# A change to a kernel

A Trainium2 kernel in raw Bass. Each change is traced through the code before it is run; then its result is given, and at the end why.

## The inputs

From the reference program:

~~~python
kernel_name = 'mk_gnn_preln_d2_gnn_r32_5f2463'
~~~

The reference program's inputs, by name, type and shape:

~~~text
x: float32 [3125, 128]
src: int32 [103125]
dst: int32 [103125]
edge_weight: float32 [103125]
L0_gnn_W_S_w: float32 [128, 128]
L0_gnn_W_S_b: float32 [128]
L0_gnn_W_N_w: float32 [128, 128]
L0_gnn_W_N_b: float32 [128]
L1_gnn_Wq: float32 [128, 128]
L1_gnn_bq: float32 [128]
L1_gnn_Wk: float32 [128, 128]
L1_gnn_bk: float32 [128]
L1_gnn_Wv: float32 [128, 128]
L1_gnn_bv: float32 [128]
L1_gnn_Ws: float32 [128, 128]
L1_gnn_bs: float32 [128]
~~~

## The kernel

This version passes the check below. Parts that the changes do not touch are left out, as marked.

~~~python
from contextlib import ExitStack
import numpy as np
import concourse.bass as bass
from concourse import mybir
ALU = mybir.AluOpType
ACT = mybir.ActivationFunctionType
AX = mybir.AxisListType.X
F32 = mybir.dt.float32
BF16 = mybir.dt.bfloat16
I32 = mybir.dt.int32
P = 128
N = 3125
D = 128
E = 103125
NT = -(-N // P)
NP = NT * P
# ... lines 17 to 27 left out
QN = 32
# ... lines 29 to 31 left out
KEYS = 2 * NT
# ... lines 33 to 36 left out
assert EC * P == EP and NQ % 2 == 0 and GP * KEYS <= 512 and 2 * SLOTS == P
BIG = 2.0 ** 100
SMALL = 2.0 ** 60
HC = 5
NC = NT // HC
CW = HC * P
CA = 3 * P
# ... lines 44 to 54 stand in the diff
FH = FD // 2
def build_gnn(nc, x, dst, dst_next, dst_rows, samples, src, edge_weight, ids, consts, slow_iota,
              ws_t, wn_t, wq, wk, wv, wskip, b_s, b_n, bq, bk, bv, b_skip, out):
    outer = ExitStack()
    with outer:
        def sem(name):
            return outer.enter_context(nc.semaphore(name))
        def sb(stack, name, shape, dt=F32):
            return stack.enter_context(nc.sbuf_tensor(name, shape, dt))
        records = nc.dram_tensor("records", (EP + TAIL, REC), BF16).ap()
        gt = nc.dram_tensor("gt", (NT, P, NT, P), F32).ap()
        wt = nc.dram_tensor("wt", (NT, P, NT, P), F32).ap()
        bank = [outer.enter_context(nc.psum_tensor(f"bank{i}", [P, 2, 512], F32)) for i in range(4)]
        def ps(i):
# ... lines 69 to 75 stand in the diff
        bcol = sb(outer, "bcol", [P, 4])
        brow = sb(outer, "brow", [P, 3, D])
        ident = sb(outer, "ident", [P, P])
        ident_b = sb(outer, "ident_b", [P, P], BF16)
        ones = sb(outer, "ones", [P, P])
        mean = sb(outer, "mean", [P, NT])
        rstd = sb(outer, "rstd", [P, NT])
        flag = sb(outer, "flag", [1, 1], I32)
# ... lines 84 to 89 stand in the diff
            sem(n) for n in ("s_samp", "s_dst", "s_src", "s_w", "s_const", "s_x", "s_wts"))
        v_step = sem("v_step")
        s_ewx = sem("s_ewx")
# ... lines 93 to 103 left out
        s_init = sem("s_init")
# ... lines 105 to 108 left out
        s_tp = sem("s_tp")
        s_hT = sem("s_hT")
        s_hn = sem("s_hn")
# ... lines 112 to 118 stand in the diff
        s1 = ExitStack()
        win_stack = ExitStack()
        xt = sb(win_stack, "xt", [P, FIELDS, NB * P], BF16)
# ... lines 122 to 177 left out
        fs_load, fs_exp, fs_cvt, fs_num, fs_oh, fs_used, fs_mm, fs_ev, fs_st, fs_free = (
            sem(n) for n in ("fs_load", "fs_exp", "fs_cvt", "fs_num", "fs_oh", "fs_used", "fs_mm", "fs_ev", "fs_st", "fs_free"))
        s3 = ExitStack()
        wload = sb(s3, "wload", [P, NL, LB, CW])
        wsb = sb(s3, "wsb", [P, 5, CW])
        s3.close()
        wl = [sem(f"wl{k}") for k in range(NL)]
        turned = sem("turned")
        wevac_a = sem("wevac_a")
        wevac_v = sem("wevac_v")
        l0_mm = sem("l0_mm")
        agg_ready = sem("agg_ready")
        agg_out = sem("agg_out")
# ... lines 191 to 215 stand in the diff
            return win4[:, :, 0:SLOTS, cell].rearrange("p (b s) e -> p b s e", s=2)
        @block.sync
        def _(sp):
            sp.dma_start(samp_i[:], samples.to_broadcast([P, NCH])).then_inc(s_samp, 16)
# ... lines 220 to 227 left out
            sp.dma_start(xs[:, 0:NT - 1, :], x[0:full, :].rearrange("(t p) f -> p t f", p=P)).then_inc(s_x, 16)
            sp.dma_start(xs[0:N - full, NT - 1, :], x[full:N, :]).then_inc(s_x, 16)
            for i, w in enumerate((ws_t, wn_t, wq, wk, wv, wskip)):
                sp.dma_start(wts[:, i, :], w).then_inc(s_wts, 16)
            for i, b in enumerate((b_s, bq, bk)):
                sp.dma_start(bcol[:, i:i + 1], b.rearrange("(p a) -> p a", a=1)).then_inc(s_wts, 16)
            for i, b in enumerate((b_n, bv, b_skip)):
                sp.dma_start(brow[:, i, :], b.rearrange("(a f) -> a f", a=1).to_broadcast([P, D])).then_inc(s_wts, 16)
            sp.wait_ge(s_rec, 1)
            sp.dma_start(records[0:EP, :].rearrange("(p c) f -> p c f", p=P), rec[:]).then_inc(s_recst, 16)
# ... lines 238 to 245 stand in the diff
            end_stage(sp, 1)
            with sp.If(slow):
# ... lines 248 to 252 left out
                with sp.Fori(0, NF) as c:
                    with sp.Fori(0, NT) as h:
                        sp.wait_ge(fs_ev, (c * NT + h) * 4 + 8)
                        for table, k in ((gt, 0), (wt, 1)):
# ... lines 257 to 260 left out
                        sp.sem_inc(fs_free, 1)
# ... lines 262 to 274 left out
            end_stage(sp, 2)
            with sp.Fori(0, NC) as c:
                first_tile = sp.snap(c * HC)
                for k in range(NL):
                    sp.wait_ge(turned, c * NT + LB * (k + 1))
                    sp.dma_start(
                        wload[:, k, :, :],
# ... lines 282 to 309 stand in the diff
            pool.memset(ones[:], 1.0).then_inc(s_init, 1)
# ... lines 311 to 316 stand in the diff
                pool.indirect_dma_start(chunk[:, k, :], None, dst_rows,
                                        bass.IndirectOffsetOnAxis(first_i[:, k:k + 1], 0)).then_inc(s_chunk, 16)
            pool.wait_ge(s_start, 1)
            pool.wait_ge(s_recst, 32)
            for k in range(NW):
                pool.indirect_dma_start(win[:, k, :], None, records,
                                        bass.IndirectOffsetOnAxis(start_i[:, k:k + 1], 0)).then_inc(s_win, 16)
# ... lines 324 to 326 left out
            end_stage(pool, 1)
            with pool.If(slow):
                pass
            with pool.Else():
                with pool.Fori(0, NQ // 2) as i:
                    for u in range(2):
                        pool.wait_ge(onehot, (i * 2 + u) * 4 + 2)
                        pool.tensor_tensor(oh_key[:, u, 3, :, :], oh_key[:, u, 0, :, :],
                                           xt[:, F_W + 2:F_W + 3, bass.ds((i * 2 + u) * QN, QN)].to_broadcast([P, KEYS, QN]),
# ... lines 336 to 356 stand in the diff
                for n, (a, k) in enumerate(TG):
                    act.wait_ge(s_tp, first_count + n + 1)
                    nc.scalar.activation(hT[:, a * P:(a + k) * P], ps(n % 2)[:, 0:k * P], ACT.Relu).then_inc(s_hT, 1)
            relu_turned(0)
            for b in range(NB):
                act.wait_ge(s_xt, b + 1)
                nc.scalar.copy(xt[:, :, b * P:(b + 1) * P],
# ... lines 364 to 367 left out
            end_stage(act, 1)
            with act.If(slow):
                act.wait_ge(fs_load, 64)
                nc.scalar.activation(f_w[:], f_w[:], ACT.Exp, scale=-1.0).then_inc(fs_exp, 1)
                with act.Fori(0, NF) as c:
                    with act.Fori(0, NT) as h:
                        act.wait_ge(fs_mm, c * NT + h + 1)
                        act.wait_ge(fs_free, c * NT + h + 1)
                        for a in range(2):
                            nc.scalar.activation(f_g[:, 0, a * FH:(a + 1) * FH], ps(a)[:, 0:FH], ACT.Identity,
                                                 bias=-SMALL, scale=BIG).then_inc(fs_ev, 1)
                            nc.scalar.copy(f_g[:, 1, a * FH:(a + 1) * FH], ps(2 + a)[:, 0:FH]).then_inc(fs_ev, 1)
            with act.Else():
                def evacuate(i, v):
                    if not (isinstance(i, int) and i == 0):
                        act.wait_ge(st[v], i * 32)
                    for u in range(2):
                        for g in range(NG):
                            act.wait_ge(groups, 2 * NG + ((i * 2 + v) * 2 + u) * NG + g + 1)
                            def place(buf):
                                half = buf[:, v, :, u * 2 * QN:(u + 1) * 2 * QN].rearrange("p h (s n) -> p n s h", s=2)
# ... lines 389 to 391 left out
                            nc.scalar.activation(place(gst), pairs(g % 2), ACT.Identity, bias=-SMALL,
                                                 scale=BIG).then_inc(evacs, 1)
# ... lines 394 to 401 left out
            with act.Fori(0, NC) as c:
                for b in range(NT):
                    act.wait_ge(turned, NT + c * NT + b + 1)
                    act.wait_ge(l0_mm, c * NT + b + 1)
                    nc.scalar.copy(wsb[:, b % 5, CA:CW], ps(2 * (b % 2) + 1)[:, 0:CW - CA]).then_inc(wevac_a, 1)
                act.wait_ge(agg_ready, c + 1)
                nc.scalar.activation(kT[:, bass.ds(c * CW, CA)], ps(4)[:, 0:CA], ACT.Relu,
                                     bias=bcol[:, 0:1]).then_inc(agg_out, 1)
                nc.scalar.activation(kT[:, bass.ds(c * CW + CA, CW - CA)], ps(5)[:, 0:CW - CA], ACT.Relu,
                                     bias=bcol[:, 0:1]).then_inc(agg_out, 1)
            act.wait_ge(s_var, 2)
            nc.scalar.activation(rstd[:], rstd[:], ACT.Sqrt, bias=eps_col[:, 0:1], scale=1.0 / D).then_inc(s_std, 1)
            relu_turned(len(TG))
            act.wait_ge(s_qb, 1)
            for n, (a, k) in enumerate(TG):
                act.wait_ge(s_kq, 2 * n + 1)
                nc.scalar.activation(kT[:, a * P:(a + k) * P], ps(2)[:, 0:k * P], ACT.Identity,
                                     bias=bcol[:, 2:3]).then_inc(s_kqev, 1)
                act.wait_ge(s_kq, 2 * n + 2)
# ... lines 421 to 450 stand in the diff
            def step(ins):
                ins.then_inc(v_step, 1)
# ... lines 453 to 458 left out
            for k in range(NW):
                step(V.tensor_scalar(junk[:, k % 2, 0:NCH], samp_f[:], nid[:, k:k + 1], 0.0, ALU.is_lt, ALU.add,
                                     accum_out=cnt[:, k:k + 1]))
# ... lines 462 to 468 stand in the diff
            dve.wait_ge(s_src, 16)
            step(V.tensor_scalar(t_i[:], src_i[:], P - 1, None, ALU.bitwise_and))
            step(V.tensor_copy(rec[:, :, R_LO], t_i[:]))
            step(V.tensor_scalar(t_i[:], src_i[:], 7, None, ALU.arith_shift_right))
            step(V.tensor_scalar(rec[:, :, R_HI], t_i[:], 1.0, None, ALU.add))
            dve.wait_ge(s_ewx, 1)
            step(V.tensor_copy(rec[:, :, R_W], w_in[:]))
            step(V.tensor_tensor(t_f[:], w_in[:], rec[:, :, R_W], ALU.subtract))
            step(V.tensor_copy(rec[:, :, R_W + 1], t_f[:]))
            step(V.tensor_tensor(t_f[:], t_f[:], rec[:, :, R_W + 1], ALU.subtract))
            V.tensor_copy(rec[:, :, R_W + 2], t_f[:]).then_inc(s_rec, 1)
            def layernorm(k):
# ... lines 481 to 484 left out
                V.tensor_reduce(rstd[:], qt3, AX, ALU.add).then_inc(s_var, 1)
                dve.wait_ge(s_std, k)
                step(V.reciprocal(mean[:], rstd[:]))
                V.tensor_tensor(kt3, kt3, mean[:].unsqueeze(2).to_broadcast([P, NT, D]), ALU.mult).then_inc(s_xn, 1)
# ... lines 489 to 495 left out
            for k in range(NW):
                step(V.tensor_scalar(junk[:, k % 2, 0:CHUNK], chunk_f[:, k, :], nid[:, k:k + 1], 0.0, ALU.is_lt, ALU.add,
                                     accum_out=cnt2[:, k:k + 1]))
            step(V.scalar_tensor_tensor(out=start_f[:], in0=first[:], scalar=float(CHUNK), in1=cnt2[:],
                                        op0=ALU.mult, op1=ALU.add))
            V.tensor_copy(start_i[:], start_f[:]).then_inc(s_start, 1)
            V.tensor_copy(lo_tab[:], ctab[:, 0:P].unsqueeze(2).to_broadcast([P, P, QN])).then_inc(s_tab, 1)
            V.tensor_copy(key_tab[:], ctab[:, 2 * P:2 * P + KEYS].unsqueeze(2).to_broadcast([P, KEYS, QN])).then_inc(s_tab, 1)
# ... lines 504 to 510 stand in the diff
                                 ALU.is_equal))
            step(V.tensor_tensor(over[:], win32[:, :, SLOTS, 0], nid[:], ALU.is_equal))
            step(V.tensor_reduce(bad[:, 1:2], over[:], AX, ALU.add))
            V.tensor_reduce(badsum[:], bad[:], AX, ALU.add).then_inc(s_bad, 1)
            V.tensor_tensor(xin_field(F_KEY), win_field(R_HI), valid[:].rearrange("p (b s) e -> p b s e", s=2),
                            ALU.mult).then_inc(s_xin, 1)
# ... lines 517 to 547 left out
            with dve.Else():
                with dve.Fori(0, NQ // 2) as i:
                    for u in range(2):
# ... lines 551 to 557 left out
                        for w in range(2):
                            V.tensor_tensor(oh_key[:, u, 1 + w, :, :], oh_key[:, u, 0, :, :], along(F_W + w, KEYS),
                                            ALU.mult).then_inc(onehot, 1)
            end_stage(dve, 2)
            with dve.Fori(0, NC) as c:
                for b in range(NT):
                    dve.wait_ge(turned, NT + c * NT + b + 1)
                    dve.wait_ge(l0_mm, c * NT + b + 1)
                    V.tensor_copy(wsb[:, b % 5, 0:CA], ps(2 * (b % 2))[:, 0:CA]).then_inc(wevac_v, 1)
            for n, (a, k) in enumerate(TG):
                dve.wait_ge(s_r0, n + 1)
                V.tensor_tensor(xs[:, a:a + k, :], xs[:, a:a + k, :],
                                ps(6 + n % 2)[:, 0:k * D].rearrange("p (t f) -> p t f", f=D), ALU.add).then_inc(s_x1, 1)
            dve.wait_ge(s_x1, len(TG))
            step(V.tensor_scalar(bcol[:, 3:4], bcol[:, 1:2], float(D) ** -0.5, None, ALU.mult))
            layernorm(2)
# ... lines 574 to 659 stand in the diff
            def turn_rows(first_count, src3, done, banks, free):
                for n, (a, k) in enumerate(TG):
                    if n >= 2:
                        pe.wait_ge(free, first_count + n - 1)
                    for j in range(k):
                        ins = T.transpose(ps(banks + n % 2)[:, j * P:(j + 1) * P], src3[:, a + j, :], ident[:])
                    ins.then_inc(done, 1)
# ... lines 667 to 669 left out
            for n, (a, k) in enumerate(TG):
# ... lines 671 to 673 left out
                for j in range(k):
                    ins = T.matmul(ps(2 + n % 2)[:, j * D:(j + 1) * D], hT[:, (a + j) * P:(a + j + 1) * P], wts[:, WN_, :],
# ... lines 676 to 682 stand in the diff
                if b >= 2:
                    pe.wait_ge(s_xtev, b - 1)
                for f in range(FIELDS):
                    ins = T.transpose(ps(4 + b % 2).bitcast(BF16)[:, f * P:(f + 1) * P], xin[:, b, f, :], ident_b[:])
                ins.then_inc(s_xt, 1)
            pe.wait_ge(s_flag, 1)
            slow = pe.value_load(flag[0:1, 0:1], min_val=0, max_val=1)
            end_stage(pe, 1)
            with pe.If(slow):
                def edge_column(first, tiles_before=None):
                    pe.wait_ge(fs_oh, 3)
                    pe.sem_clear(fs_oh)
                    if first:
                        pe.wait_ge(fs_ev, tiles_before * 4 + 4)
                    for k in range(2):
                        for a in range(2):
                            ins = T.matmul(ps(2 * k + a)[:, 0:FH], f_oh[:], f_od[:, k, a * FH:(a + 1) * FH], start=first,
# ... lines 700 to 707 left out
            with pe.Else():
                with pe.Fori(0, NQ // 2) as i:
                    for u in range(2):
# ... lines 711 to 713 left out
                        for g in range(NG):
                            pe.wait_ge(evacs, (q * NG + g) * 2 + 2)
                            for j in range(GP):
# ... lines 717 to 721 left out
                                ins = T.matmul(ps(g % 2)[:, j * KEYS:(j + 1) * KEYS], lo, oh_key[:, u, 0, :, p],
                                               start=True, stop=True)
                            ins.then_inc(groups, 1)
            end_stage(pe, 2)
            with pe.Fori(0, NC) as c:
                def turn(b):
# ... lines 728 to 730 left out
                    for s in (wevac_a, wevac_v):
                        pe.wait_ge(s, c * NT + max(b, 1))
                    for h in range(HC):
                        to = ps(2 * (b % 2))[:, h * P:(h + 1) * P] if h < 3 else ps(2 * (b % 2) + 1)[:, (h - 3) * P:(h - 2) * P]
                        ins = T.transpose(to, wload[:, k, b % LB, h * P:(h + 1) * P], ident[:])
                    ins.then_inc(turned, 1)
# ... lines 737 to 744 stand in the diff
                    if b + 1 < NT:
                        turn(b + 1)
                    if b == 0:
                        pe.wait_ge(agg_out, c * 2 + 2)
                    product(b)
                T.matmul(ps(4)[:, 0:CA], wts[:, WS_, :], hT[:, bass.ds(c * CW, CA)], start=False, stop=True)
                T.matmul(ps(5)[:, 0:CW - CA], wts[:, WS_, :], hT[:, bass.ds(c * CW + CA, CW - CA)], start=False,
                         stop=True).then_inc(agg_ready, 1)
            pe.wait_ge(agg_out, 2 + 2 * NC)
# ... lines 754 to 756 left out
            pe.wait_ge(s_hT, 2 * len(TG))
            for n, (a, k) in enumerate(TG):
                if n >= 1:
                    pe.wait_ge(s_kqev, 2 * n - 1)
                T.matmul(ps(2)[:, 0:k * P], wts[:, WK_, :], hT[:, a * P:(a + k) * P], start=True, stop=True).then_inc(s_kq, 1)
                if n >= 1:
                    pe.wait_ge(s_kqev, 2 * n)
                T.matmul(ps(3)[:, 0:k * P], wts[:, WQ_, :], hT[:, a * P:(a + k) * P], start=True, stop=True).then_inc(s_kq, 1)
                if n >= 2:
                    pe.wait_ge(s_vev, n - 1)
                for j in range(k):
# ... lines 768 to 832 stand in the diff
           L1_gnn_Wk, L1_gnn_bk, L1_gnn_Wv, L1_gnn_bv, L1_gnn_Ws, L1_gnn_bs):
    import concourse.bacc as bacc
# ... lines 835 to 865 left out
    res = run_bass_kernel_spmd(nc, [{f"in_{k}": v for k, v in arrays.items()}], core_ids=[0])
    return res.results[0]["out_0"]
~~~

## The check

Each version is built for the chip and then run in the instruction-level simulator with its race detector on. The run must end, and the outputs must be finite and agree with the reference within bounds. A version can fail by a data race, a semaphore race, a deadlock, NaN or inf, wrong values, a read of memory that it has not written, or a refusal by the build. The simulator fills memory that was never written with NaN and refuses most reads of bytes that still belong to an earlier tile.

## Change 1, to the kernel above

~~~diff
--- before.py
+++ after.py
@@ -44,11 +44,13 @@
 LB = 5
 NL = NT // LB
 assert NC * HC == NT and NL * LB == NT
-SB = 320
-NS = NP // SB
-SG = -(-NT // 2)
-assert NS * SB == NP and 2 * SB == 5 * P and NS % 2 == 0
-MT = [(0, P), (P, P), (2 * P, SB - 2 * P)]
+SG = [(0, 7), (7, 6), (13, 6), (19, 6)]
+NSG = len(SG)
+RING = 4
+LOOP_FROM, LOOPS = 3, (NT - 4) // RING
+LOOP_TO = LOOP_FROM + LOOPS * RING
+STEPS = NT + 3
+assert sum(n for _, n in SG) == NT and NSG % 2 == 0 and LOOP_TO < NT
 TG = [(a, min(4, NT - a)) for a in range(0, NT, 4)]
 FD = 640
 NF = NP // FD
@@ -69,7 +71,7 @@
             return bank[i // 2][:, i % 2, :]
         xs = sb(outer, "xs", [P, NT, D])
         hT = sb(outer, "hT", [P, NP])
-        hv = sb(outer, "hv", [P, NT, D])
+        hv = sb(outer, "hv", [P, NT, D + 1])
         kT = sb(outer, "kT", [P, NP])
         qT = sb(outer, "qT", [P, NP])
         wts = sb(outer, "wts", [P, 6, D])
@@ -84,6 +86,7 @@
         eps_col = sb(outer, "eps_col", [P, 1])
         WS_, WN_, WQ_, WK_, WV_, WX_ = range(6)
         kt3 = kT[:].rearrange("p (t f) -> p t f", t=NT)
+        hT3 = hT[:].rearrange("p (t f) -> p t f", t=NT)
         qt3 = qT[:].rearrange("p (t f) -> p t f", t=NT)
         stage_end = sem("stage_end")
         s_samp, s_dst, s_src, s_w, s_const, s_x, s_wts = (
@@ -112,7 +115,8 @@
         s_hnev = sem("s_hnev")
         s_xt = sem("s_xt")
         s_xtev = sem("s_xtev")
-        stage = [0]
+        s_skip = sem("s_skip")
+        s_skipev = sem("s_skipev")
         def end_stage(eng, k):
             eng.drain().then_inc(stage_end, 1)
             eng.wait_ge(stage_end, 5 * k)
@@ -191,25 +195,30 @@
         s_r0, s_x1, s_kq, s_kqev, s_v, s_vev, s_qb = (
             sem(n) for n in ("s_r0", "s_x1", "s_kq", "s_kqev", "s_v", "s_vev", "s_qb"))
         s4 = ExitStack()
-        gl_sb = sb(s4, "gl_sb", [P, 2, NT, SB])
-        sm = sb(s4, "sm", [P, 2, NT, SB])
-        mx = sb(s4, "mx", [P, SB])
-        mcol = sb(s4, "mcol", [P, 3])
-        diag = sb(s4, "diag", [P, 3, P])
-        mbc = sb(s4, "mbc", [P, 2, SB])
+        gl_sb = sb(s4, "gl_sb", [P, RING, NT * P])
+        sm = sb(s4, "sm", [P, RING, NT * P])
+        mx = sb(s4, "mx", [P, P])
+        mcol = sb(s4, "mcol", [P, 1])
+        diag = sb(s4, "diag", [P, P])
+        mbc = sb(s4, "mbc", [P, 2, P])
+        rden = sb(s4, "rden", [P, 2, 1])
+        pre = sb(s4, "pre", [P, 2, D])
+        pos = sb(s4, "pos", [P, 2, D])
+        neg = sb(s4, "neg", [P, 2, D])
+        res = sb(s4, "res", [P, 2, D])
         s4.close()
-        s5 = ExitStack()
-        fin = sb(s5, "fin", [P, len(TG), 3, 4 * D])
-        s5.close()
-        gl = [sem("gl0"), sem("gl1")]
+        gl = [sem(f"gl{k}") for k in range(RING)]
         s_ready, masked, mx_ready, mt_ready, m_ready, dg_ready, mb_ready, mbc_ready = (
             sem(n) for n in ("s_ready", "masked", "mx_ready", "mt_ready", "m_ready", "dg_ready", "mb_ready", "mbc_ready"))
-        sub_done, exp_done, p_done, num_ready, denp_ready, den_ready, rd_ready, out_done = (
-            sem(n) for n in ("sub_done", "exp_done", "p_done", "num_ready", "denp_ready", "den_ready", "rd_ready", "out_done"))
-        f_mm, f_ev, f_exp, f_fin, f_st = (sem(n) for n in ("f_mm", "f_ev", "f_exp", "f_fin", "f_st"))
-        denp = mx
-        rden = diag[:].rearrange("p a b -> p (a b)")[:, 0:SB]
+        sub_done, exp_done, p_done, num_ready, rd_ready, pre_ready = (
+            sem(n) for n in ("sub_done", "exp_done", "p_done", "num_ready", "rd_ready", "pre_ready"))
+        pos_ready, pos_step, elu_exp, out_ready = (sem(n) for n in ("pos_ready", "pos_step", "elu_exp", "out_ready"))
+        out_st = [sem("out_st0"), sem("out_st1")]
         block = outer.enter_context(nc.Block())
+        def score_bank(g):
+            return bank[g % 2][:].rearrange("p a b -> p (a b)")
+        def live(t):
+            return not isinstance(t, int) or 0 <= t < NT
         def xin_field(f):
             return xin[:, :, f, :].rearrange("p b (s e) -> p b s e", s=2)
         def win_field(cell):
@@ -238,8 +247,9 @@
             sp.dma_start(records[EP:EP + TAIL, :], rpad[:].bitcast(BF16)).then_inc(s_recst, 16)
             sp.wait_ge(s_recst, 32)
             for s, n in ((groups, 2 * NG), (evacs, 4), (turned, NT), (l0_mm, 5), (masked, 2),
-                         (wevac_a, 1), (wevac_v, 1), (agg_out, 2), (num_ready, 1), (out_done, 1),
-                         (sub_done, SG), (p_done, 2 * SG), (fs_used, 1), (fs_ev, 4), (fs_free, 1)):
+                         (wevac_a, 1), (wevac_v, 1), (agg_out, 2), (num_ready, RING), (mbc_ready, 1),
+                         (sub_done, 2 * NSG), (p_done, RING * NSG), (pre_ready, 2), (out_ready, 2),
+                         (out_st[0], 16), (out_st[1], 16), (fs_used, 1), (fs_ev, 4), (fs_free, 1)):
                 sp.sem_inc(s, n)
             sp.wait_ge(s_flag, 1)
             slow = sp.value_load(flag[0:1, 0:1], min_val=0, max_val=1)
@@ -282,28 +292,27 @@
                         wt[LB * k:LB * (k + 1), :, bass.ds(first_tile, HC), :].rearrange("b p h n -> p b (h n)"),
                     ).then_inc(wl[k], 16)
             end_stage(sp, 3)
-            half = P // 2
-            pieces = (((0, 0, P), (1, 0, P), (2, 0, half)), ((2, half, half), (3, 0, P), (4, 0, P)))
-            def load_g(i, u):
-                tiles = [sp.snap(i * 5 + b) for b, _, _ in pieces[u]]
-                sp.wait_ge(p_done, (i * 2 + u + 1) * SG)
-                at = 0
-                for tile, (_, n0, n) in zip(tiles, pieces[u]):
-                    sp.dma_start(gl_sb[:, u, :, at:at + n],
-                                 gt[bass.ds(tile, 1), :, :, n0:n0 + n].rearrange("b p h n -> (b p) h n")).then_inc(gl[u], 16)
-                    at += n
-            with sp.Fori(0, NS // 2) as i:
-                load_g(i, 0)
-                load_g(i, 1)
-            end_stage(sp, 4)
-            for n, (a, k) in enumerate(TG):
-                sp.wait_ge(f_fin, n + 1)
-                if a + k < NT:
-                    sp.dma_start(out[a * P:(a + k) * P, :].rearrange("(t p) f -> p t f", p=P),
-                                 fin[:, n, 2, :].rearrange("p (t f) -> p t f", f=D)).then_inc(f_st, 16)
+            def load_g(t, v):
+                tile = t if isinstance(t, int) else sp.snap(t)
+                sp.wait_ge(p_done, (t + 1) * NSG)
+                sp.dma_start(gl_sb[:, v, :], gt[bass.ds(tile, 1), :, :, :].rearrange("b p h n -> (b p) (h n)")).then_inc(gl[v], 16)
+            def store_rows(t, u):
+                sp.wait_ge(out_ready, 2 + t + 1)
+                if isinstance(t, int):
+                    rows = min(P, N - t * P)
+                    sp.dma_start(out[t * P:t * P + rows, :], res[0:rows, u, :]).then_inc(out_st[u], 16)
                 else:
-                    sp.dma_start(out[a * P:N, :], fin[0:N - a * P, n, 2, 0:D]).then_inc(f_st, 16)
-            sp.wait_ge(f_st, 16 * len(TG))
+                    sp.dma_start(out[bass.ds(sp.snap(t * P), P), :], res[:, u, :]).then_inc(out_st[u], 16)
+            for t in range(RING + 1):
+                load_g(t, t % RING)
+            with sp.Fori(0, (NT - 5) // RING) as i:
+                for k in range(RING):
+                    load_g(i * RING + k + 5, (k + 5) % RING)
+                    store_rows(i * RING + k, k % 2)
+            for t in range((NT - 5) // RING * RING, NT):
+                store_rows(t, t % 2)
+            sp.wait_ge(out_st[0], 16 + 16 * (-(-NT // 2)))
+            sp.wait_ge(out_st[1], 16 + 16 * (NT // 2))
         @block.gpsimd
         def _(pool):
             pool.memset(xs[:, NT - 1, :], 0.0).then_inc(s_x0, 1)
@@ -311,6 +320,7 @@
             pool.memset(rpad[:, 0:1], float(PAD_NODE)).then_inc(s_init, 1)
             pool.memset(rpad[:, 1:REC // 2], 0.0).then_inc(s_init, 1)
             pool.memset(rec32[:, :, 3], 0.0).then_inc(s_init, 1)
+            pool.memset(hv[:, :, D:D + 1], 1.0).then_inc(s_init, 1)
             pool.memset(eps_col[:], EPS).then_inc(s_init, 1)
             pool.wait_ge(s_idx, 1)
             for k in range(NW):
@@ -336,21 +346,37 @@
                                            ALU.mult).then_inc(part3, 1)
             end_stage(pool, 2)
             end_stage(pool, 3)
-            def subtract_max(sbk, u):
-                pool.wait_ge(mbc_ready, sbk + 1)
-                for g in range(SG):
-                    n = min(2, NT - 2 * g)
-                    pool.tensor_tensor(sm[:, u, 2 * g:2 * g + n, :], sm[:, u, 2 * g:2 * g + n, :],
-                                       mbc[:, u:u + 1, :].to_broadcast([P, n, SB]), ALU.subtract).then_inc(sub_done, 1)
-            with pool.Fori(0, NS // 2) as i:
-                subtract_max(i * 2, 0)
-                subtract_max(i * 2 + 1, 1)
-            end_stage(pool, 4)
+            def subtract_max(t, v):
+                pool.wait_ge(mbc_ready, 1 + t + 1)
+                for a, n in SG:
+                    part = sm[:, v, a * P:(a + n) * P].rearrange("p (h d) -> p h d", d=P)
+                    pool.tensor_tensor(part, part, mbc[:, v % 2:v % 2 + 1, :].to_broadcast([P, n, P]),
+                                       ALU.subtract).then_inc(sub_done, 1)
+            def elu_rows(t, u, uses):
+                pool.wait_ge(pos_ready, t + 1)
+                pool.wait_ge(out_st[u], 16 * uses + 16)
+                pool.tensor_tensor(res[:, u, :], pos[:, u, :],
+                                   xs[:, bass.ds(t, 1), :].rearrange("p t f -> p (t f)"), ALU.add).then_inc(pos_step, 1)
+                pool.wait_ge(pos_step, t + 1)
+                pool.wait_ge(elu_exp, 3 * t + 3)
+                pool.tensor_tensor(res[:, u, :], res[:, u, :], neg[:, u, :], ALU.add).then_inc(out_ready, 1)
+            def pool_step(t, v, uses):
+                if live(t - 1):
+                    subtract_max(t - 1, (v - 1) % RING)
+                if live(t - 3):
+                    elu_rows(t - 3, (v - 3) % 2, uses)
+            for t in range(LOOP_FROM):
+                pool_step(t, t % RING, 0)
+            with pool.Fori(0, LOOPS) as i:
+                for k in range(RING):
+                    pool_step(i * RING + LOOP_FROM + k, (LOOP_FROM + k) % RING, i * (RING // 2) + (LOOP_FROM + k - 3) // 2)
+            for t in range(LOOP_TO, STEPS):
+                pool_step(t, t % RING, (t - 3) // 2)
         @block.scalar
         def _(act):
             act.wait_ge(s_w, 16)
             nc.scalar.activation(w_in[:], w_in[:], ACT.Exp, scale=-1.0).then_inc(s_ewx, 1)
-            act.wait_ge(s_init, 5)
+            act.wait_ge(s_init, 6)
             act.wait_ge(s_var, 1)
             nc.scalar.activation(rstd[:], rstd[:], ACT.Sqrt, bias=eps_col[:, 0:1], scale=1.0 / D).then_inc(s_std, 1)
             def relu_turned(first_count):
@@ -421,30 +447,33 @@
                 nc.scalar.activation(qT[:, a * P:(a + k) * P], ps(3)[:, 0:k * P], ACT.Identity,
                                      bias=bcol[:, 3:4], scale=float(D) ** -0.5).then_inc(s_kqev, 1)
             end_stage(act, 3)
-            def spread(sbk, u):
-                act.wait_ge(mb_ready, sbk + 1)
-                if not (isinstance(sbk, int) and sbk == 0):
-                    act.wait_ge(sub_done, sbk * SG)
-                nc.scalar.copy(mbc[:, u, :], ps(7)[:, 0:SB]).then_inc(mbc_ready, 1)
-            def exps(sbk, u):
-                for g in range(SG):
-                    n = min(2, NT - 2 * g)
-                    act.wait_ge(sub_done, SG + sbk * SG + g + 1)
-                    nc.scalar.activation(sm[:, u, 2 * g:2 * g + n, :], sm[:, u, 2 * g:2 * g + n, :],
-                                         ACT.Exp).then_inc(exp_done, 1)
-            spread(0, 0)
-            with act.Fori(0, NS // 2 - 1) as i:
-                exps(i * 2, 0)
-                spread(i * 2 + 1, 1)
-                exps(i * 2 + 1, 1)
-                spread(i * 2 + 2, 0)
-            exps(NS - 2, 0)
-            spread(NS - 1, 1)
-            exps(NS - 1, 1)
-            end_stage(act, 4)
-            for n, (a, k) in enumerate(TG):
-                act.wait_ge(f_ev, 4 * n + 2)
-                nc.scalar.activation(fin[:, n, 1, 0:k * D], fin[:, n, 1, 0:k * D], ACT.Exp).then_inc(f_exp, 1)
+            def act_step(t, v):
+                if live(t - 1):
+                    w, s = (v - 1) % RING, t - 1
+                    act.wait_ge(mb_ready, s + 1)
+                    act.wait_ge(sub_done, s * NSG + NSG)
+                    nc.scalar.copy(mbc[:, w % 2, :], ps(7)[:, 0:P]).then_inc(mbc_ready, 1)
+                    for g, (a, n) in enumerate(SG):
+                        act.wait_ge(sub_done, 2 * NSG + s * NSG + g + 1)
+                        part = sm[:, w, a * P:(a + n) * P]
+                        nc.scalar.activation(part, part, ACT.Exp).then_inc(exp_done, 1)
+                if live(t - 3):
+                    d, part = t - 3, neg[:, (v - 3) % 2, :]
+                    act.wait_ge(pre_ready, 2 + d + 1)
+                    act.wait_ge(out_ready, d + 1)
+                    nc.scalar.activation(part, pre[:, (v - 3) % 2, :], ACT.Relu, scale=-1.0).then_inc(elu_exp, 1)
+                    nc.scalar.activation(pos[:, (v - 3) % 2, :], pre[:, (v - 3) % 2, :], ACT.Relu).then_inc(pos_ready, 1)
+                    act.wait_ge(elu_exp, 3 * d + 1)
+                    nc.scalar.activation(part, part, ACT.Exp, scale=-1.0).then_inc(elu_exp, 1)
+                    act.wait_ge(elu_exp, 3 * d + 2)
+                    nc.scalar.activation(part, part, ACT.Identity, bias=-1.0).then_inc(elu_exp, 1)
+            for t in range(LOOP_FROM):
+                act_step(t, t % RING)
+            with act.Fori(0, LOOPS) as i:
+                for k in range(RING):
+                    act_step(i * RING + LOOP_FROM + k, (LOOP_FROM + k) % RING)
+            for t in range(LOOP_TO, STEPS):
+                act_step(t, t % RING)
         @block.vector
         def _(dve):
             steps = [0]
@@ -462,7 +491,7 @@
             step(V.tensor_scalar(first[:], cnt[:], -1.0, 0.0, ALU.add, ALU.max))
             V.tensor_copy(first_i[:], first[:]).then_inc(s_idx, 1)
             dve.wait_ge(s_dst, 32)
-            dve.wait_ge(s_init, 5)
+            dve.wait_ge(s_init, 6)
             step(V.tensor_copy(rec32[:, :, 0], dst_i[:]))
             step(V.tensor_tensor(t_f[:], dstn_i[:], dst_i[:], ALU.is_lt))
             step(V.tensor_reduce(bad[:, 0:1], t_f[:], AX, ALU.add))
@@ -504,7 +533,7 @@
             dve.wait_ge(s_wts, 16 * 12)
             for n, (a, k) in enumerate(TG):
                 dve.wait_ge(s_hn, n + 1)
-                V.tensor_tensor(hv[:, a:a + k, :], ps(2 + n % 2)[:, 0:k * D].rearrange("p (t f) -> p t f", f=D),
+                V.tensor_tensor(hv[:, a:a + k, 0:D], ps(2 + n % 2)[:, 0:k * D].rearrange("p (t f) -> p t f", f=D),
                                 brow[:, 0:1, :].to_broadcast([P, k, D]), ALU.add).then_inc(s_hnev, 1)
             dve.wait_ge(s_win, 16 * NW)
             step(V.tensor_tensor(valid[:], win32[:, :, 0:SLOTS, 0], nid[:].unsqueeze(2).to_broadcast([P, NW, SLOTS]),
@@ -574,86 +603,72 @@
             V.tensor_scalar(bcol[:, 3:4], bcol[:, 1:2], float(D) ** -0.5, None, ALU.mult).then_inc(s_qb, 1)
             for n, (a, k) in enumerate(TG):
                 dve.wait_ge(s_v, n + 1)
-                V.tensor_tensor(hv[:, a:a + k, :], ps(4 + n % 2)[:, 0:k * D].rearrange("p (t f) -> p t f", f=D),
+                V.tensor_tensor(hv[:, a:a + k, 0:D], ps(4 + n % 2)[:, 0:k * D].rearrange("p (t f) -> p t f", f=D),
                                 brow[:, 1:2, :].to_broadcast([P, k, D]), ALU.add).then_inc(s_vev, 1)
+                dve.wait_ge(s_skip, n + 1)
+                V.tensor_tensor(hT3[:, a:a + k, :], ps(6 + n % 2)[:, 0:k * D].rearrange("p (t f) -> p t f", f=D),
+                                brow[:, 2:3, :].to_broadcast([P, k, D]), ALU.add).then_inc(s_skipev, 1)
             end_stage(dve, 3)
-            def tiles_of(g):
-                return 2 * g, min(2, NT - 2 * g)
-            def g_view(u, g):
-                a, n = tiles_of(g)
-                return gl_sb[:, u, a:a + n, :]
-            def sm_view(u, g):
-                a, n = tiles_of(g)
-                return sm[:, u, a:a + n, :]
-            def mask(sbk, u, par, g):
-                a, n = tiles_of(g)
-                dve.wait_ge(s_ready, sbk * SG + g + 1)
-                V.tensor_tensor(sm_view(u, g),
-                                bank[(par + g) % 2][:, 0:n, 0:SB],
-                                g_view(u, g), ALU.min).then_inc(masked, 1)
-            def weigh(sbk, u, g):
-                dve.wait_ge(exp_done, sbk * SG + g + 1)
-                V.scalar_tensor_tensor(out=sm_view(u, g), in0=g_view(u, g), scalar=0.0, in1=sm_view(u, g),
+            def mask(t, v, g):
+                a, n = SG[g]
+                dve.wait_ge(s_ready, t * NSG + g + 1)
+                V.tensor_tensor(sm[:, v, a * P:(a + n) * P], score_bank(g)[:, 0:n * P],
+                                gl_sb[:, v, a * P:(a + n) * P], ALU.min).then_inc(masked, 1)
+            def weigh(t, v, g):
+                a, n = SG[g]
+                dve.wait_ge(exp_done, t * NSG + g + 1)
+                part = sm[:, v, a * P:(a + n) * P]
+                V.scalar_tensor_tensor(out=part, in0=gl_sb[:, v, a * P:(a + n) * P], scalar=0.0, in1=part,
                                        op0=ALU.max, op1=ALU.mult).then_inc(p_done, 1)
-            def open_mask(sbk, i, u):
-                dve.wait_ge(gl[u], i * 48 + 48)
-                if not isinstance(sbk, int):
-                    dve.wait_ge(num_ready, sbk)
-            def maxima(sbk, u):
-                dve.wait_ge(masked, 2 + (sbk + 1) * SG)
-                V.tensor_reduce(mx[:], sm[:, u, :, :].rearrange("p h d -> p d h"), AX, ALU.max).then_inc(mx_ready, 1)
-                dve.wait_ge(mt_ready, sbk + 1)
-                V.tensor_reduce(mcol[:, 0:2], ps(6)[:, 0:2 * P].rearrange("p (a b) -> p a b", a=2), AX, ALU.max).then_inc(m_ready, 1)
-                V.tensor_reduce(mcol[0:MT[2][1], 2:3], ps(6)[0:MT[2][1], 2 * P:3 * P], AX, ALU.max).then_inc(m_ready, 1)
-                dve.wait_ge(m_ready, sbk * 2 + 2)
-                for c, (a, w) in enumerate(MT):
-                    V.tensor_scalar(diag[0:w, c, 0:w], ident[0:w, 0:w], mcol[0:w, c:c + 1], None, ALU.mult).then_inc(dg_ready, 1)
-            def finish(sbk, u):
-                dve.wait_ge(p_done, 2 * SG + (sbk + 1) * SG)
-                V.tensor_reduce(denp[:], sm[:, u, :, :].rearrange("p h d -> p d h"), AX, ALU.add).then_inc(denp_ready, 1)
-                dve.wait_ge(den_ready, sbk + 1)
-                V.tensor_scalar(rden, ps(5)[:, 0:SB], 1.0, None, ALU.max).then_inc(rd_ready, 1)
-                dve.wait_ge(rd_ready, sbk * 2 + 1)
-                V.reciprocal(rden, rden).then_inc(rd_ready, 1)
-                dve.wait_ge(rd_ready, sbk * 2 + 2)
-                dve.wait_ge(num_ready, 1 + sbk + 1)
-                V.tensor_tensor(qT[:, bass.ds(sbk * SB, SB)], ps(4)[:, 0:SB], rden, ALU.mult).then_inc(out_done, 1)
-            def both(i, u, last=False):
-                w = 1 - u
-                if not last:
-                    open_mask(i * 2 + u + 1, i + u, w)
-                for g in range(SG):
-                    if not last:
-                        mask(i * 2 + u + 1, w, w, g)
-                    weigh(i * 2 + u, u, g)
-                if not last:
-                    maxima(i * 2 + u + 1, w)
-                    dve.wait_ge(mb_ready, i * 2 + u + 2)
-                finish(i * 2 + u, u)
-            open_mask(0, 0, 0)
-            for g in range(SG):
-                mask(0, 0, 0, g)
-            maxima(0, 0)
-            with dve.Fori(0, NS // 2 - 1) as i:
-                both(i, 0)
-                both(i, 1)
-            both(NS // 2 - 1, 0)
-            both(NS // 2 - 1, 1, last=True)
-            end_stage(dve, 4)
-            for n, (a, k) in enumerate(TG):
-                w, t, o = (fin[:, n, j, 0:k * D] for j in range(3))
-                dve.wait_ge(f_mm, n + 1)
-                V.tensor_tensor(w.rearrange("p (t f) -> p t f", f=D),
-                                ps(n % 2)[:, 0:k * D].rearrange("p (t f) -> p t f", f=D),
-                                brow[:, 2:3, :].to_broadcast([P, k, D]), ALU.add).then_inc(f_ev, 1)
-                dve.wait_ge(f_ev, 4 * n + 1)
-                V.tensor_scalar(t, w, 0.0, None, ALU.min).then_inc(f_ev, 1)
-                V.tensor_scalar(w, w, 0.0, None, ALU.max).then_inc(f_ev, 1)
-                dve.wait_ge(f_ev, 4 * n + 3)
-                V.tensor_tensor(w, w, xs[:, a:a + k, :].rearrange("p t f -> p (t f)"), ALU.add).then_inc(f_ev, 1)
-                dve.wait_ge(f_ev, 4 * n + 4)
-                dve.wait_ge(f_exp, n + 1)
-                V.scalar_tensor_tensor(out=o, in0=t, scalar=-1.0, in1=w, op0=ALU.add, op1=ALU.add).then_inc(f_fin, 1)
+            def dve_step(t, v, turn):
+                now, before, two, three = live(t), live(t - 1), live(t - 2), live(t - 3)
+                v2, u3 = (v - 2) % RING, (v - 3) % 2
+                if now:
+                    dve.wait_ge(gl[v], turn * 16 + 16)
+                    dve.wait_ge(num_ready, t + 1)
+                    mask(t, v, 0)
+                if before:
+                    dve.wait_ge(mt_ready, t)
+                    V.tensor_reduce(mcol[:], ps(6)[:, 0:P], AX, ALU.max).then_inc(m_ready, 1)
+                if two:
+                    weigh(t - 2, v2, 0)
+                if before:
+                    dve.wait_ge(m_ready, t)
+                    V.tensor_scalar(diag[:], ident[:], mcol[:, 0:1], None, ALU.mult).then_inc(dg_ready, 1)
+                if three:
+                    dve.wait_ge(num_ready, RING + t - 2)
+                    V.tensor_scalar(rden[:, u3, :], ps(4 + u3)[:, D:D + 1], 1.0, None, ALU.max).then_inc(rd_ready, 1)
+                if now:
+                    mask(t, v, 1)
+                if three:
+                    dve.wait_ge(rd_ready, 2 * (t - 3) + 1)
+                    V.reciprocal(rden[:, u3, :], rden[:, u3, :]).then_inc(rd_ready, 1)
+                if two:
+                    weigh(t - 2, v2, 1)
+                if now:
+                    mask(t, v, 2)
+                if three:
+                    dve.wait_ge(rd_ready, 2 * (t - 3) + 2)
+                    dve.wait_ge(out_ready, t - 3 + 1)
+                    V.scalar_tensor_tensor(out=pre[:, u3, :], in0=ps(4 + u3)[:, 0:D], scalar=rden[:, u3, :],
+                                           in1=hT[:, bass.ds((t - 3) * P, P)], op0=ALU.mult,
+                                           op1=ALU.add).then_inc(pre_ready, 1)
+                if two:
+                    weigh(t - 2, v2, 2)
+                if now:
+                    mask(t, v, 3)
+                if two:
+                    weigh(t - 2, v2, 3)
+                if now:
+                    dve.wait_ge(masked, 2 + (t + 1) * NSG)
+                    V.tensor_reduce(mx[:], sm[:, v, :].rearrange("p (h d) -> p d h", d=P), AX, ALU.max).then_inc(mx_ready, 1)
+            for t in range(LOOP_FROM):
+                dve_step(t, t % RING, 0)
+            with dve.Fori(0, LOOPS) as i:
+                for k in range(RING):
+                    dve_step(i * RING + LOOP_FROM + k, (LOOP_FROM + k) % RING, i + (LOOP_FROM + k) // RING)
+            for t in range(LOOP_TO, STEPS):
+                dve_step(t, t % RING, t // RING)
         @block.tensor
         def _(pe):
             T = nc.tensor
@@ -676,7 +691,7 @@
                                    start=True, stop=True)
                 ins.then_inc(s_hn, 1)
             pe.wait_ge(s_bad, 1)
-            pe.wait_ge(s_init, 5)
+            pe.wait_ge(s_init, 6)
             T.matmul(ps(6)[0:1, 0:1], badsum[:], ones[:, 0:1], start=True, stop=True).then_inc(s_badsum, 1)
             pe.wait_ge(s_xin, FIELDS)
             for b in range(NB):
@@ -737,8 +752,8 @@
                 def product(b):
                     for s in (wevac_a, wevac_v):
                         pe.wait_ge(s, 1 + c * NT + b + 1)
-                    T.matmul(ps(4)[:, 0:CA], hv[:, b, :], wsb[:, b % 5, 0:CA], start=b == 0, stop=False)
-                    T.matmul(ps(5)[:, 0:CW - CA], hv[:, b, :], wsb[:, b % 5, CA:CW], start=b == 0,
+                    T.matmul(ps(4)[:, 0:CA], hv[:, b, 0:D], wsb[:, b % 5, 0:CA], start=b == 0, stop=False)
+                    T.matmul(ps(5)[:, 0:CW - CA], hv[:, b, 0:D], wsb[:, b % 5, CA:CW], start=b == 0,
                              stop=False).then_inc(l0_mm, 1)
                 turn(0)
                 for b in range(NT):
@@ -768,65 +783,65 @@
                     ins = T.matmul(ps(4 + n % 2)[:, j * D:(j + 1) * D], hT[:, (a + j) * P:(a + j + 1) * P], wts[:, WV_, :],
                                    start=True, stop=True)
                 ins.then_inc(s_v, 1)
+                if n >= 2:
+                    pe.wait_ge(s_skipev, n - 1)
+                for j in range(k):
+                    ins = T.matmul(ps(6 + n % 2)[:, j * D:(j + 1) * D], hT[:, (a + j) * P:(a + j + 1) * P], wts[:, WX_, :],
+                                   start=True, stop=True)
+                ins.then_inc(s_skip, 1)
             end_stage(pe, 3)
-            def scores(sbk, u, g):
-                n = min(2, NT - 2 * g)
-                pe.wait_ge(masked, sbk * SG + g + 1)
+            def scores(t, g):
+                a, n = SG[g]
+                pe.wait_ge(masked, t * NSG + g + 1)
                 for j in range(n):
-                    h = 2 * g + j
-                    ins = T.matmul(bank[(u + g) % 2][:, j, 0:SB], kT[:, h * P:(h + 1) * P], qT[:, bass.ds(sbk * SB, SB)],
-                                   start=True, stop=True)
+                    ins = T.matmul(score_bank(g)[:, j * P:(j + 1) * P], kT[:, (a + j) * P:(a + j + 1) * P],
+                                   qT[:, bass.ds(t * P, P)], start=True, stop=True)
                 ins.then_inc(s_ready, 1)
-            def values(sbk, u, g):
-                pe.wait_ge(p_done, 2 * SG + sbk * SG + g + 1)
+            def values(t, v, g):
+                a, n = SG[g]
+                pe.wait_ge(p_done, RING * NSG + t * NSG + g + 1)
                 if g == 0:
-                    pe.wait_ge(out_done, sbk + 1)
-                for h in range(2 * g, min(2 * g + 2, NT)):
-                    ins = T.matmul(ps(4)[:, 0:SB], hv[:, h, :], sm[:, u, h, :], start=h == 0, stop=h == NT - 1)
-                if g == SG - 1:
+                    pe.wait_ge(pre_ready, t + 1)
+                for h in range(a, a + n):
+                    ins = T.matmul(ps(4 + v % 2)[:, 0:D + 1], sm[:, v, h * P:(h + 1) * P], hv[:, h, :], start=h == 0,
+                                   stop=h == NT - 1)
+                if g == NSG - 1:
                     ins.then_inc(num_ready, 1)
-            def maxima_turn(sbk):
-                pe.wait_ge(mx_ready, sbk + 1)
-                for c, (a, w) in enumerate(MT):
-                    ins = T.transpose(ps(6)[0:w, c * P:(c + 1) * P], mx[:, a:a + w], ident[:])
-                ins.then_inc(mt_ready, 1)
-                pe.wait_ge(dg_ready, sbk * 3 + 3)
-                for c, (a, w) in enumerate(MT):
-                    ins = T.matmul(ps(7)[:, a:a + w], ones[0:w, :], diag[0:w, c, 0:w], start=True, stop=True)
-                ins.then_inc(mb_ready, 1)
-            def sums(sbk):
-                pe.wait_ge(denp_ready, sbk + 1)
-                T.matmul(ps(5)[:, 0:SB], ones[:], denp[:], start=True, stop=True).then_inc(den_ready, 1)
-            def both_pe(i, u, last=False):
-                w = 1 - u
-                if not last:
-                    scores(i * 2 + u + 1, w, 0)
-                    scores(i * 2 + u + 1, w, 1)
-                for g in range(SG):
-                    values(i * 2 + u, u, g)
-                    if not last and g + 2 < SG:
-                        scores(i * 2 + u + 1, w, g + 2)
-                if not last:
-                    maxima_turn(i * 2 + u + 1)
-                sums(i * 2 + u)
-            for g in range(SG):
-                scores(0, 0, g)
-            maxima_turn(0)
-            with pe.Fori(0, NS // 2 - 1) as i:
-                both_pe(i, 0)
-                both_pe(i, 1)
-            both_pe(NS // 2 - 1, 0)
-            both_pe(NS // 2 - 1, 1, last=True)
-            end_stage(pe, 4)
-            for n, (a, k) in enumerate(TG):
-                if n >= 2:
-                    pe.wait_ge(f_ev, 4 * (n - 2) + 1)
-                for j in range(k):
-                    t = a + j
-                    T.matmul(ps(n % 2)[:, j * D:(j + 1) * D], qT[:, t * P:(t + 1) * P], ident[:], start=True, stop=False)
-                    ins = T.matmul(ps(n % 2)[:, j * D:(j + 1) * D], hT[:, t * P:(t + 1) * P], wts[:, WX_, :],
-                                   start=False, stop=True)
-                ins.then_inc(f_mm, 1)
+            def pe_step(t, v):
+                now, before, two = live(t), live(t - 1), live(t - 2)
+                following = live(t + 1)
+                if before:
+                    pe.wait_ge(mx_ready, t)
+                    T.transpose(ps(6)[:, 0:P], mx[:], ident[:]).then_inc(mt_ready, 1)
+                if now:
+                    scores(t, 2)
+                if two:
+                    values(t - 2, (v - 2) % RING, 0)
+                if before:
+                    pe.wait_ge(dg_ready, t)
+                    pe.wait_ge(mbc_ready, t)
+                    T.matmul(ps(7)[:, 0:P], ones[:], diag[:], start=True, stop=True).then_inc(mb_ready, 1)
+                if now:
+                    scores(t, 3)
+                if two:
+                    values(t - 2, (v - 2) % RING, 1)
+                if following:
+                    scores(t + 1, 0)
+                if two:
+                    values(t - 2, (v - 2) % RING, 2)
+                if following:
+                    scores(t + 1, 1)
+                if two:
+                    values(t - 2, (v - 2) % RING, 3)
+            scores(0, 0)
+            scores(0, 1)
+            for t in range(LOOP_FROM):
+                pe_step(t, t % RING)
+            with pe.Fori(0, LOOPS) as i:
+                for k in range(RING):
+                    pe_step(i * RING + LOOP_FROM + k, (LOOP_FROM + k) % RING)
+            for t in range(LOOP_TO, STEPS):
+                pe_step(t, t % RING)
 def _layout(a, pad, value):
     return np.concatenate([a, np.full((pad,) + a.shape[1:], value, a.dtype)])
 def kernel(x, src, dst, edge_weight, L0_gnn_W_S_w, L0_gnn_W_S_b, L0_gnn_W_N_w, L0_gnn_W_N_b, L1_gnn_Wq, L1_gnn_bq,
~~~

### Trace

1. Hunks in order.
- Constants: SG is four groups (7, 6, 6, 6 tiles), NSG=4, RING=4, LOOP_FROM=3, LOOPS=(25-4)//4=5, LOOP_TO=23, STEPS=28.
- hv gains column D; hT3 is a row view of hT; s_skip and s_skipev are new.
- s4 is resized to RING=4 slots of NT*P, with rden, pre, pos, neg, res; fin goes.
- Semaphores are replaced; out_st has two. Presets: num_ready 4, mbc_ready 1, sub_done 8, p_done 16, pre_ready 2, out_ready 2, out_st 16 each.
- sync: whole-tile loads and row stores. gpsimd: ones column, subtract_max, elu_rows. scalar: spread, exps, ELU parts. vector: mask, weigh, maxima, division. tensor: skip product, transposed-role values, step pipeline. end_stage 4 is dropped on all five engines.

2. Space and shapes. gl_sb and sm are 4*3200*4 = 51,200 bytes each, against 64,000 before; the small tiles add about 6 KiB and hv adds 100 bytes. s4 shrinks. `score_bank(g)` is 1024 fp32 over two banks; seven tiles need 896 columns, and each 128-column matmul stays inside one 512-column bank. The values output is 129 columns, 516 bytes, inside one bank as the Trainium skill's PSUM page requires.

3. Ones column: who writes hv[..., D]? `pool.memset(hv[:, :, D:D + 1], 1.0).then_inc(s_init, 1)` raises the memset count to six (ones, two rpad, rec32, hv, eps_col). The printed waits in scalar, vector and tensor all became 6. The vector writes now address 0:D only, so nothing overwrites the ones. The stage barriers also stand between the memset and `values`.

4. Skip product in stage 3. Does writing hT3 destroy a transposed tile still needed? For group n, PE issues K, Q, V, then skip, all reading tiles a..a+k, and `s_skip` rides on the last. The TensorE page states that matmuls complete in program order, so s_skip n+1 means all four reads ended. Later groups read other columns.
Banks 6 and 7 were last read through s_x1; PE's `pe.wait_ge(s_hT, 2 * len(TG))` follows layernorm(2), which follows `dve.wait_ge(s_x1, len(TG))`. From n=2, `pe.wait_ge(s_skipev, n - 1)` frees the bank. brow row 2 is b_skip and WX_ is wskip. This hunk holds.

5. Loop coverage. In-loop t is 3..22, where live returns True for every neighbour: t-3 ≥ 0 and t+1 ≤ 23. The tail 23..27 is static: t=24 has no following, t=25 handles 24/23/22, t=27 ends tile 24. Slots: (3+k)%4 equals t%4. turn = i+(3+k)//4 equals t//4. For the pool, uses = 2i+k//2 equals d//2, where d=t-3.

6. Loads. `sp.wait_ge(p_done, (t + 1) * NSG)` passes for t=0..3 on the preset 16; t=4 needs 20, so tile 0 is weighed before slot 0 is reloaded. The weigh follows the mask, so both readers are done. Each gl[v] has one DMA in flight, and vector waits 16*turn+16. Prologue loads 0..4 and the five trips load 5..24; stores cover 0..19, then 20..24.
Could the load/store order on sync stall? Load 6 sits behind store 0, which needs step 3; vector needs load 6 only at step 6. No cycle there.

7. Scores. Index q=4t+g waits masked q+1 with preset 2, so masks 0..q-2 are done; group parity continues over tiles because NSG is even. PE order is (0,0),(0,1),(0,2),(0,3),(1,0)... in sequence. Step 10: mask(10,0) lets scores(10,2) run; mask(10,1) lets scores(10,3); mask(10,2) lets scores(11,0); mask(10,3) lets scores(11,1). Vector's interleaved weighs come before those masks in the order PE consumes them.
weigh(8,·) needs exps of tile 8, issued by scalar at step 9 after PE's step-9 mb_ready, itself after values(7,0). No edge points forward.

8. Maxima. mx is overwritten at the end of step t after `dve.wait_ge(mt_ready, t)`, so tile t-1's transpose is complete. ps(6) is rewritten after mx_ready t, which follows vector's completed m_ready wait. mcol gets `dve.wait_ge(m_ready, t)` before diag reads it. diag is rewritten after mt_ready t, and PE's transpose for t-1 follows its matmul for t-2. ps(7): `pe.wait_ge(mbc_ready, t)` with preset 1 means tile t-2 was copied. mbc: sub_done 4s+4 with preset 8 means tiles through s-2 were subtracted. All closed.

9. Values and division. lhsT is sm [key, destination] and rhs is hv [key, 129], giving [destination, 129]; column 128 is the denominator. The accumulation over h=0..24 owns bank 4 or 5 alone, so no other `first_mm` clears its bits. `pe.wait_ge(pre_ready, t + 1)` with preset 2 means tile t-2 left that bank. Meanwhile vector reads tile t-3's bank, of opposite parity to t-2's.
`num_ready` preset 4: the wait RING+t-2 = 4+d+1 is tile d complete; mask's t+1 is tile t-4 complete. For rden, the waits 2d+1 and 2d+2 separate max, reciprocal and use. The Vector page says that the DRAIN after every DVE op does not make such reads safe; these waits do.

10. ELU. neg = exp(-relu(-pre))-1 and pos = relu(pre), with waits 3d+1, 3d+2 and pool's 3d+3. The Identity bias -1.0 has the same form as the existing `bias=-SMALL`, though the builder's constant handling is not printed. out_ready d+1 with preset 2 means tile d-2 is fully consumed, so pre, pos and neg are free. The two pool additions have pos_step between them, as GPSIMD requires.

11. out_st. The DMA page says a DMA semaphore must be 0 at first use, yet out_st begins at 16. Can that make an ambiguous wait? The preset comes from sync before `end_stage(sp, 1)`. Store d needs out_ready, which needs pool's `out_st[u] >= 16*uses+16`, so d=2 needs 32: preset plus tile 0's full store. Only one store per semaphore is in flight, so partial counts cannot mix. Final counts are 16+16*13 and 16+16*12, matching 13 even and 12 odd tiles. The last store has 3125-3072=53 rows, in bounds.

12. Math check. The old finishing read qT as num/den through identity and added the skip to it; the new one adds hT rows, which hold x@Wskip + b_skip, per destination tile. The residual xs is row-major with matching t. Padding destinations give denominator max(0,1)=1, finite.

13. Weighing. No fault was found. The riskiest access is the reuse of PSUM banks 4 and 5 by `values` beside the division, closed by `pe.wait_ge(pre_ready, t + 1)`. Residual doubt lies in the preset DMA semaphore, the bias constant and the omitted lines. The forecast is a pass.

Verdict before the run: it passes the check (chance of passing: 84 in 100).

### Result

The version passed the check.

## Why change 1 passed

A near version failed with a semaphore race:

~~~text
SemaphoreRace: Pool (I-693) waits for semaphore $191 out_st >= 48, which can be met by SP (I-290) (incremented it to 48) and also by SP (I-312) (incremented it to 64): on hardware the wait may pass after either.
~~~

From that version to this one (the hunks that bear on the fault; 2 others are left out):

~~~diff
--- before.py
+++ after.py
@@ -212,6 +213,6 @@
         sub_done, exp_done, p_done, num_ready, rd_ready, pre_ready = (
             sem(n) for n in ("sub_done", "exp_done", "p_done", "num_ready", "rd_ready", "pre_ready"))
-        neg_ready, pos_step, elu_exp, out_ready, out_st = (
-            sem(n) for n in ("neg_ready", "pos_step", "elu_exp", "out_ready", "out_st"))
+        pos_ready, pos_step, elu_exp, out_ready = (sem(n) for n in ("pos_ready", "pos_step", "elu_exp", "out_ready"))
+        out_st = [sem("out_st0"), sem("out_st1")]
         block = outer.enter_context(nc.Block())
         def score_bank(g):
@@ -249,5 +250,5 @@
                          (wevac_a, 1), (wevac_v, 1), (agg_out, 2), (num_ready, RING), (mbc_ready, 1),
                          (sub_done, 2 * NSG), (p_done, RING * NSG), (pre_ready, 2), (out_ready, 2),
-                         (out_st, 32), (fs_used, 1), (fs_ev, 4), (fs_free, 1)):
+                         (out_st[0], 16), (out_st[1], 16), (fs_used, 1), (fs_ev, 4), (fs_free, 1)):
                 sp.sem_inc(s, n)
             sp.wait_ge(s_flag, 1)
@@ -300,7 +301,7 @@
                 if isinstance(t, int):
                     rows = min(P, N - t * P)
-                    sp.dma_start(out[t * P:t * P + rows, :], res[0:rows, u, :]).then_inc(out_st, 16)
+                    sp.dma_start(out[t * P:t * P + rows, :], res[0:rows, u, :]).then_inc(out_st[u], 16)
                 else:
-                    sp.dma_start(out[bass.ds(sp.snap(t * P), P), :], res[:, u, :]).then_inc(out_st, 16)
+                    sp.dma_start(out[bass.ds(sp.snap(t * P), P), :], res[:, u, :]).then_inc(out_st[u], 16)
             for t in range(RING + 1):
                 load_g(t, t % RING)
@@ -311,5 +312,6 @@
             for t in range((NT - 5) // RING * RING, NT):
                 store_rows(t, t % 2)
-            sp.wait_ge(out_st, 32 + 16 * NT)
+            sp.wait_ge(out_st[0], 16 + 16 * (-(-NT // 2)))
+            sp.wait_ge(out_st[1], 16 + 16 * (NT // 2))
         @block.gpsimd
         def _(pool):
@@ -351,27 +353,24 @@
                     pool.tensor_tensor(part, part, mbc[:, v % 2:v % 2 + 1, :].to_broadcast([P, n, P]),
                                        ALU.subtract).then_inc(sub_done, 1)
-            def elu_rows(t, u):
-                pool.wait_ge(pre_ready, 2 + t + 1)
-                pool.tensor_scalar(neg[:, u, :], pre[:, u, :], 0.0, None, ALU.min).then_inc(neg_ready, 1)
-                pool.wait_ge(out_st, 16 * t + 16)
-                pool.tensor_scalar(res[:, u, :], pre[:, u, :], 0.0, -1.0, ALU.max, ALU.add).then_inc(pos_step, 1)
-                pool.wait_ge(pos_step, 2 * t + 1)
-                pool.tensor_tensor(res[:, u, :], res[:, u, :],
+            def elu_rows(t, u, uses):
+                pool.wait_ge(pos_ready, t + 1)
+                pool.wait_ge(out_st[u], 16 * uses + 16)
+                pool.tensor_tensor(res[:, u, :], pos[:, u, :],
                                    xs[:, bass.ds(t, 1), :].rearrange("p t f -> p (t f)"), ALU.add).then_inc(pos_step, 1)
-                pool.wait_ge(pos_step, 2 * t + 2)
-                pool.wait_ge(elu_exp, t + 1)
+                pool.wait_ge(pos_step, t + 1)
+                pool.wait_ge(elu_exp, 3 * t + 3)
                 pool.tensor_tensor(res[:, u, :], res[:, u, :], neg[:, u, :], ALU.add).then_inc(out_ready, 1)
-            def pool_step(t, v):
+            def pool_step(t, v, uses):
                 if live(t - 1):
                     subtract_max(t - 1, (v - 1) % RING)
                 if live(t - 3):
-                    elu_rows(t - 3, (v - 3) % 2)
+                    elu_rows(t - 3, (v - 3) % 2, uses)
             for t in range(LOOP_FROM):
-                pool_step(t, t % RING)
+                pool_step(t, t % RING, 0)
             with pool.Fori(0, LOOPS) as i:
                 for k in range(RING):
-                    pool_step(i * RING + LOOP_FROM + k, (LOOP_FROM + k) % RING)
+                    pool_step(i * RING + LOOP_FROM + k, (LOOP_FROM + k) % RING, i * (RING // 2) + (LOOP_FROM + k - 3) // 2)
             for t in range(LOOP_TO, STEPS):
-                pool_step(t, t % RING)
+                pool_step(t, t % RING, (t - 3) // 2)
         @block.scalar
         def _(act):
~~~

The easiest place to break is the reuse of the two `res` buffers: Pool overwrites `res[:, u, :]` while an earlier store of that buffer may still be in flight. What keeps it right is one semaphore per buffer, `out_st = [sem("out_st0"), sem("out_st1")]`, with Pool's `pool.wait_ge(out_st[u], 16 * uses + 16)`. Store d is issued only after `out_ready` for tile d, and that increment follows Pool's wait for store d-2 of the same buffer. So at most one store per semaphore is in flight, and only that store can bring the value to the awaited number.

The near version kept one `out_st`, preset 32, with `pool.wait_ge(out_st, 16 * t + 16)`. For t=2 that asks 48, meaning store 0 has ended. Store 1, from the other buffer, needs only `out_ready`, so it can be in flight too, and its increments can supply the 48. The message says this: `out_st >= 48` can be met by the SP instruction that brought it to 48 and also by the one that brought it to 64. The pair is likely stores 0 and 1.

The message gives the fault, a wait that either of two stores can meet; for a wait on only one of several stores in flight, the skill's DMA page gives the cure: one semaphore per in-flight slot, not one per stream.

The trace in hindsight. The forecast was right. Step 11 decided it: "Only one store per semaphore is in flight, so partial counts cannot mix" names the mechanism, and its sums recount: 16+16*13 and 16+16*12, 13 even and 12 odd tiles, 53 last rows. Step 6 holds likewise for gl[v].

One step gives a wrong reason and one goes beyond the page, though their conclusions hold. Step 7 says that the weighs "come before those masks", but in `dve_step` each `weigh(t - 2, v2, g)` follows `mask(t, v, g)` and precedes the next mask; PE waits for them in that same order, so no cycle forms. Step 10 says that `pos_step` stands between the two additions "as GPSIMD requires"; the GPSIMD page's own warning is for partitions that a different core wrote, and here all operands start at partition 0, so the page's warning does not cover this pair, but `pos_step` does order it. Step 8's orderings for mcol and diag are true.

The pass settles, for the simulator, step 11's doubt about the preset and step 13's about the bias constant. Whether a preset DMA semaphore is sound on the chip is not run. Step 13 names the omitted lines as residual doubt.

To carry over. When a change adds double-buffered stores, check that no two stores whose increments go to one semaphore can be in flight while another engine waits for only one of them; here a semaphore per buffer, with the next store gated on the previous one's wait, gives that.
